# Graph message passing and layer normalisation, then a top-2 expert layer

A Trainium2 kernel in raw Bass, and a series of changes to it. Each change is traced through the code, then its result is given.

The kernel handles 16 graphs of 512 nodes as 8 pairs, each pair being `Q` = 8 blocks of 128 nodes. Every engine runs `pair_steps`, and step `n` works on pair `n` (loads and "A" statistics), pair `n - 1` (normalised nodes and messages), pair `n - 2` (residual and "B" statistics) and pair `n - 3` (routing and scatter to DRAM). A second loop, `tile_steps`, then takes tiles of 512 scattered rows through the two expert matrices, which are held as high and low halves. Counting semaphores order all hand-overs between engines, and buffers such as `row`, `row16` and `upd` have two copies chosen by `q`.

## The inputs

The reference program's inputs, by name, type and shape:

~~~text
x: float32 [16, 512, 128]
adj: int32 [16, 512, 512]
L0_gnn_W_msg: float32 [128, 128]
L0_gnn_W_upd: float32 [128, 128]
L0_gnn_bias: float32 [128]
L0_ffn_Wr: float32 [128, 8]
L0_ffn_br: float32 [8]
L0_ffn_ln_g: float32 [8, 128]
L0_ffn_ln_b: float32 [8, 128]
L0_ffn_W1: float32 [8, 128, 512]
L0_ffn_b1: float32 [8, 512]
L0_ffn_W2: float32 [8, 512, 128]
L0_ffn_b2: float32 [8, 128]
~~~

## The kernel

This version passes the check below. Parts that the changes do not touch are left out, as marked.

~~~python
import concourse.bass as bass
from concourse import mybir
from contextlib import ExitStack
def graph_then_experts_kernel(nc, x, adj, W_msg, W_upd, bias, Wr, br, ln_g, ln_b, W1, b1, W2, b2, out):
    fp32, fp16, i32, u32 = mybir.dt.float32, mybir.dt.float16, mybir.dt.int32, mybir.dt.uint32
    ALU = mybir.AluOpType
    ACT = mybir.ActivationFunctionType
    AX = mybir.AxisListType.X
    P = 128
    B, N, D = x.shape
    E, _, HID = W1.shape
    K = 2
    T = N // P
    C = HID // P
    NODES = B * N
    H = B // 2
    Q = 2 * T
    ROWS = 512
    SUB = ROWS // P
    REGION = NODES + ROWS
    TILES = K * NODES // ROWS + E - 1
    SPARE = E * REGION
    RW = D + 1
    NOWHERE = 1 << 20
    EPS = 1e-5
    WSCALE = 64.0
    FAR = 3e38
    rows = nc.dram_tensor("expert_rows", [SPARE + ROWS, RW], fp32, kind="Internal").ap()
    results = nc.dram_tensor("expert_results", [K * NODES, D], fp32, kind="Internal").ap()
    ctx = ExitStack()
    with ctx:
        def sb(name, shape, dt=fp32):
            return ctx.enter_context(nc.sbuf_tensor(name, shape, dt))
        def pb(name, shape, dt=fp32):
            return ctx.enter_context(nc.psum_tensor(name, shape, dt))
        def sem(name):
            return ctx.enter_context(nc.semaphore(name))
# ... lines 38 to 176 left out
        def pair_steps(eng, step):
            for n in range(4):
                step(n, n % 2)
            with eng.Fori(4, H - 1, 2) as n:
                step(n, 0)
                step(n + 1, 1)
            for n in (H, H + 1, H + 2):
                step(n, n % 2)
        def tile_steps(eng, step):
            for n in range(4):
                step(n, n % 2)
            with eng.Fori(4, TILES - 2, 2) as n:
                step(n, 0)
                step(n + 1, 1)
            for n in (TILES - 1, TILES, TILES + 1):
                step(n, n % 2)
        def has(n, lag, count=H):
            return not isinstance(n, int) or 0 <= n - lag < count
        def later(n, least):
            return not isinstance(n, int) or n >= least
        def loaded(eng, name, n, q, each=16):
            eng.wait_ge(s[f"{name}{q}"], each * (n // 2 + 1) if isinstance(n, int) else (n - q) * (each // 2) + each)
        def scattered(p, q):
            return 16 * K * Q * (p // 2) if isinstance(p, int) else 8 * K * Q * (p - q)
        def at(n):
            return slice(n, n + 1) if isinstance(n, int) else bass.ds(n, 1)
        def pair_of(p):
            return slice(2 * p, 2 * p + 2) if isinstance(p, int) else bass.ds(2 * p, 2)
        def pair_x2(p, g=None):
            part = slice(0, Q) if g is None else slice(g * T, (g + 1) * T)
            return x2[:, at(p), part, :].rearrange("p o t d -> p (o t) d")
        def block_x2(p, t):
            return x2[:, at(p), t, :].rearrange("p o d -> p (o d)")
        def graph(tensor, b):
            return tensor[at(b)]
        @block.sync
        def _(sp):
            def step(n, q):
                if has(n, 0):
                    if later(n, 2):
                        sp.wait_ge(s["dvarA"], n - 1)
                    sp.dma_start(x2[:, at(n), :, :].rearrange("p o t d -> p (o t) d"),
                                 x[pair_of(n)].rearrange("g (t p) d -> p (g t) d", p=P)).then_inc(s[f"x_in{q}"], 16)
                    for g in range(2):
                        if later(n, 1):
                            sp.wait_ge(s["adj16"], 2 * n + g - 1)
                        sp.dma_start(adj_int[g][:, :, :], adj[at(2 * n + g)].rearrange("o (t p) n -> p (o t) n", p=P))\
                            .then_inc(s[f"adj_in{g}"], 16)
                if has(n, 3):
                    sp.wait_ge(s["row_low"], 2 * (n - 3) + 2)
                    sp.dma_start(row[1 - q][:, 1, :, 0:D], row[1 - q][:, 0, :, 0:D]).then_inc(s[f"row_copied{1 - q}"], 16)
# ... lines 228 to 230 left out
            for i in range(2):
                sp.dma_start(W1_raw[i], W1.rearrange("e d h -> d e h")[:, 4 * i:4 * i + 4, :]).then_inc(s["w1_in"], 16)
            sp.wait_ge(s["sum_ps"], H)
            for i in range(4):
                sp.dma_start(W2_raw[i], W2.rearrange("e (c h) d -> h (e c) d", h=P)[:, 2 * C * i:2 * C * (i + 1), :])\
                    .then_inc(s["w2_in"], 16)
            sp.wait_ge(s["const_pool"], 1)
            sp.wait_ge(s["free_int"], 1)
# ... lines 239 to 243 left out
            for q in range(2):
                sp.wait_ge(s[f"scattered{q}"], 16 * K * Q * (H // 2))
            sp.wait_ge(s["table"], 1)
            def load_tile(t, q):
                start = sp.value_load(tile_row[0:1, at(t)], min_val=0, max_val=SPARE)
                if later(t, 2):
                    sp.wait_ge(s["tT_ps"], t - 1)
                    sp.wait_ge(s["result_row"], t - 1)
                sp.dma_start(tin[q][:, :, :], rows[bass.ds(start, ROWS), :].rearrange("(s p) w -> p s w", p=P)).then_inc(s[f"tin{q}"], 16)
# ... lines 253 to 261 left out
            def load_results(b, q):
                if later(b, 2):
                    sp.wait_ge(s["first"], b - 1)
                    sp.wait_ge(s["second"], b - 1)
                for k in range(K):
                    sp.dma_start(yk[q][:, k, :, :], graph(by_graph, b)[:, k].rearrange("o p t d -> p (o t) d")).then_inc(s[f"yk{q}"], 16)
# ... lines 268 to 273 left out
        def _(pool):
# ... lines 275 to 303 left out
            def hold(before):
                if later(before, 1):
                    pool.wait_ge(s["held"], before)
                pool.tensor_tensor(held[:, :], ones16[:, 0:1], ones16[:, 0:1], ALU.mult).then_inc(s["held"], 1)
            def scatter(n, q):
                if not has(n, 3):
                    return
                p, q = n - 3, 1 - q
                pool.wait_ge(s["dest"], p + 1)
                loaded(pool, "row_copied", p, q)
                hold(p)
                for k in range(K):
                    for t in range(Q):
                        pool.indirect_dma_start(rows, bass.IndirectOffsetOnAxis(ap=dest[q][:, k, t:t + 1], axis=0),
                                                row[q][:, k, t, :], None).then_inc(s[f"scattered{q}"], 16)
            pair_steps(pool, scatter)
            def send(t, q):
                pool.wait_ge(s["y"], t + 1)
                hold(t + H)
                for u in range(SUB):
                    idx = send_to[q][:, u:u + 1]
                    pool.indirect_dma_start(results, bass.IndirectOffsetOnAxis(ap=idx, axis=0), y[q][:, u, :], None,
                                            bounds_check=K * NODES - 1, oob_is_err=False).then_inc(s[f"sent{q}"], 16)
# ... lines 327 to 331 left out
        def _(pe):
# ... lines 333 to 340 left out
            pe.wait_ge(s["bias_low"], 1)
            pe.wait_ge(s["b1T"], 1)
            def turn_rows(p, g, q):
                pe.wait_ge(s["row_low"], 2 * p + g + 1)
# ... lines 345 to 352 left out
            def turn_nodes(p, g):
                pe.wait_ge(s["xn"], 2 * p + g + 1)
                if g or later(p, 1):
                    pe.wait_ge(s["xnT"], 2 * p + g)
                for t in range(T):
                    last = pe.transpose(ps_xnT[:, t * P:(t + 1) * P], xn[:, g * T + t, :], ident[:, :])
                last.then_inc(s["xnT_ps"], 1)
            def logits(p):
                pe.wait_ge(s["rowT"], 2 * p + 2)
                for t in range(Q):
                    to = ps_logit[:, t * E:(t + 1) * E]
                    high, low = (rowT[:, part, t * P:(t + 1) * P] for part in range(2))
                    pe.matmul(to, high, Wrh[:, :], start=True, stop=False)
                    pe.matmul(to, high, Wrl[:, :], start=False, stop=False)
                    last = pe.matmul(to, low, Wrh[:, :], start=False, stop=True)
                last.then_inc(s["logit_ps"], 1)
            def messages(p, g):
                pe.wait_ge(s["xnT"], 2 * p + g + 1)
                if later(p, 1):
                    pe.wait_ge(s["msg_low"], 2 * p + g - 1)
                for t in range(T):
                    a = g * N + t * P
                    last = pe.matmul(ps_msg[g][:, t * D:(t + 1) * D], xnT[:, a:a + P], Wm_sb[:, :], start=True, stop=True)
                last.then_inc(s["msg_ps"], 1)
# ... lines 377 to 386 left out
            def rank(p):
                pe.wait_ge(s["member"], p + 1)
                pe.matmul(ps_rank[:, :], earlier[:, :], member[:, :, :].rearrange("p t e -> p (t e)"), start=True, stop=False)
                for k in range(1, Q):
                    pe.matmul(ps_rank[:, k * E:Q * E], ones16[:, :], member[:, 0:Q - k, :].rearrange("p t e -> p (t e)"),
                              start=False, stop=(k == Q - 1))
                for t in range(Q):
                    last = pe.matmul(ps_placed[:, :], ones16[:, :], member[:, t, :], start=(t == 0), stop=(t == Q - 1))
                last.then_inc(s["rank_ps"], 1)
# ... lines 396 to 406 left out
            def degrees(p, q):
                for g in range(2):
                    for j in range(T):
                        for i in range(T):
                            last = pe.matmul(ps_deg[:, g * T + j:g * T + j + 1], adj16[q][g][:, i, j * P:(j + 1) * P],
                                             ones16[:, 0:1], start=(i == 0), stop=(i == T - 1))
                last.then_inc(s["sum_ps"], 1)
            def step(n, q):
                for g in range(2):
                    if has(n, 3):
                        turn_rows(n - 3, g, 1 - q)
                    if has(n, 1):
                        turn_nodes(n - 1, g)
                if has(n, 3):
                    if has(n, 2):
                        pe.wait_ge(s["degw"], n - 1)
                    logits(n - 3)
                if has(n, 1):
                    messages(n - 1, 0)
                    messages(n - 1, 1)
                    updates(n - 1, 0)
                    updates(n - 1, 1)
                if has(n, 3):
                    rank(n - 3)
                if has(n, 1):
                    neighbours(n - 1, 0, 1 - q)
                    neighbours(n - 1, 1, 1 - q)
                    if has(n, 3):
                        pe.wait_ge(s["pos"], n - 2)
                        pe.wait_ge(s["free_row"], n - 2)
                    elif has(n, 2):
                        pe.wait_ge(s["degw"], n - 1)
                    degrees(n - 1, 1 - q)
            pair_steps(pe, step)
            pe.wait_ge(s["w1_in"], 32)
            pe.wait_ge(s["free_row"], H)
            for e in range(E):
# ... lines 444 to 447 left out
            pe.wait_ge(s["table"], 1)
            pe.wait_ge(s["h_bias"], 1)
            pe.wait_ge(s["upd"], B)
            pe.wait_ge(s["rowT"], B)
# ... lines 452 to 454 left out
            def expert(t):
                return pe.value_load(tile_expert[0:1, at(t)], min_val=0, max_val=E - 1)
# ... lines 457 to 465 left out
            def hidden(t, q, e):
                pe.wait_ge(s["tT"], t + 1)
                for c in range(C):
                    if c % 2 == 0 and later(t, 1):
                        pe.wait_ge(s["gel"], 2 * t + c // 2 - 1)
                    w = bass.ds(e * HID + c * P, P)
                    high, low = tT[q][:, 0, :], tT[q][:, 1, :]
                    pe.matmul(ps_h[c], W1h[:, w], high, start=True, stop=False)
                    pe.matmul(ps_h[c], W1h[:, w], low, start=False, stop=False)
                    pe.matmul(ps_h[c], W1l[:, w], high, start=False, stop=True).then_inc(s["h_ps"], 1)
            def output(t, q, e):
                if later(t, 2):
                    pe.wait_ge(s["y"], t - 1)
                for u in range(SUB):
                    to = ps_y[q][:, u * D:(u + 1) * D]
                    for c in range(C):
                        if u == 0 and c % 2 == 0:
                            pe.wait_ge(s["gell"], 2 * t + c // 2 + 1)
                        w = bass.ds(e * C * D + c * D, D)
                        gh = gelh[q][:, c, u * P:(u + 1) * P]
                        gl = gell[q][:, c, u * P:(u + 1) * P]
                        pe.matmul(to, gh, W2h[:, w], start=(c == 0), stop=False)
                        pe.matmul(to, gh, W2l[:, w], start=False, stop=False)
                        last = pe.matmul(to, gl, W2h[:, w], start=False, stop=(c == C - 1))
                last.then_inc(s["y_ps"], 1)
            def tile_step(n, q):
                if has(n, -1, TILES):
                    turn(n + 1, 1 - q)
                if has(n, 0, TILES):
                    hidden(n, q, expert(n))
                if has(n, 1, TILES):
                    output(n - 1, 1 - q, expert(n - 1))
# ... lines 498 to 500 left out
        def _(act):
            for dst, src in gain_loads[0:3] + const_loads:
                act.dma_start(dst, src).then_inc(s["const_in"], 16)
            act.wait_ge(s["gbT_ps"], 1)
            act.mul(gain[:, :], ps_rowT[:, 0:E], WSCALE).then_inc(s["gain"], 1)
            act.activation(offset[:, :], ps_rowT[:, E:2 * E], ACT.Copy).then_inc(s["offset"], 1)
            act.activation(b1T[:, :], ps_rowT[:, 2 * E:2 * E + E * C], ACT.Copy).then_inc(s["b1T"], 1)
            act.wait_ge(s["const_pool"], 1)
            act.wait_ge(s["gain"], 1)
            def nodes(p, g):
                act.wait_ge(s["shiftA"], p + 1)
                if later(p, 1):
                    act.wait_ge(s["xnT_ps"], 2 * p + g - 1)
                for t in range(g * T, (g + 1) * T):
                    last = act.activation(xn[:, t, :], block_x2(p, t), ACT.Identity, bias=shiftA[:, t:t + 1],
                                          scale=rs["A"][:, t:t + 1])
                last.then_inc(s["xn"], 1)
            def turned_rows(p, g):
                act.wait_ge(s["rowT_ps"], 2 * p + g + 1)
                if g == 0 and later(p, 1):
                    act.wait_ge(s["logit_ps"], p)
                act.activation(rowT[:, :, g * N:(g + 1) * N], ps_rowT[:, :].bitcast(fp16).rearrange("p (a n) -> p a n", a=2), ACT.Copy)\
                   .then_inc(s["rowT"], 1)
            def turned_nodes(p, g):
                act.wait_ge(s["xnT_ps"], 2 * p + g + 1)
                if g == 0 and later(p, 1):
                    act.wait_ge(s["upd_ps"], 2 * p)
                act.activation(xnT[:, g * N:(g + 1) * N], ps_xnT[:, :], ACT.Copy).then_inc(s["xnT"], 1)
            def convert(p, g, q):
                act.wait_ge(s[f"adj_in{g}"], 16 * (p + 1))
                if later(p, 2):
                    act.wait_ge(s["sum_ps"], p - 1)
                act.activation(adj16[q][g][:, :, :], adj_int[g][:, :, :], ACT.Copy).then_inc(s["adj16"], 1)
            def root(p, w):
                act.wait_ge(s[f"dvar{w}"], p + 1)
                if later(p, 1):
                    act.wait_ge(s[f"rs{w}"], p)
                act.activation(sd[w][:, :], dvar[w][:, :], ACT.Sqrt, scale=1.0 / D, bias=eps_col[:, :]).then_inc(s[f"sd{w}"], 1)
            def root2(p, q):
                act.wait_ge(s["dvar2"], p + 1)
                act.activation(sd2[q][:, :], dvar2[:, :], ACT.Sqrt, scale=1.0 / D, bias=eps_col[:, :]).then_inc(s["sd2"], 1)
            def high_messages(p, g, q):
                part = slice(g * T, (g + 1) * T)
                act.wait_ge(s["msg_ps"], 2 * p + g + 1)
                act.activation(msgh[q][:, part, :], ps_msg[g][:, :].rearrange("p (t d) -> p t d", t=T), ACT.Copy)\
                   .then_inc(s["msg_high"], 1)
            def updates(p, g, q):
                part = slice(g * T, (g + 1) * T)
                act.wait_ge(s["upd_ps"], 2 * p + g + 1)
                if g == 0 and later(p, 2):
                    act.wait_ge(s["summed"], p - 1)
                act.activation(upd[q][:, part, :], ps_upd[:, :].rearrange("p (t d) -> p t d", t=T), ACT.Copy).then_inc(s["upd"], 1)
            def high_rows(p, q):
                for g in range(2):
                    part = slice(g * T, (g + 1) * T)
                    act.wait_ge(s["row32"], 2 * p + g + 1)
                    if g == 0 and later(p, 2):
                        act.wait_ge(s[f"scattered{q}"], scattered(p, q))
                    act.activation(row16[q][:, part, 0:D], row32[:, part, :], ACT.Copy).then_inc(s["row_high"], 1)
            def step(n, q):
                if has(n, 1):
                    nodes(n - 1, 0)
                if has(n, 3):
                    turned_rows(n - 3, 0)
                if has(n, 1):
                    nodes(n - 1, 1)
                    turned_nodes(n - 1, 0)
                if has(n, 3):
                    turned_rows(n - 3, 1)
                if has(n, 1):
                    turned_nodes(n - 1, 1)
                if has(n, 0):
                    convert(n, 0, q)
                if has(n, 1):
                    high_messages(n - 1, 0, 1 - q)
                    high_messages(n - 1, 1, 1 - q)
                if has(n, 2):
                    root(n - 2, "B")
                if has(n, 1):
                    updates(n - 1, 0, 1 - q)
                if has(n, 2):
                    root2(n - 2, q)
                if has(n, 1):
                    updates(n - 1, 1, 1 - q)
                if has(n, 0):
                    convert(n, 1, q)
                    root(n, "A")
                if has(n, 2):
                    high_rows(n - 2, q)
            pair_steps(act, step)
            act.wait_ge(s["w1_in"], 32)
            for e in range(E):
                last = act.activation(W1h[:, e * HID:(e + 1) * HID], W1_raw[e // 4][:, e % 4, :], ACT.Copy, scale=gain[:, e:e + 1])
            last.then_inc(s["w1h"], 1)
            act.wait_ge(s["w2_in"], 64)
            for i in range(4):
                last = act.mul(W2h[:, i * 2 * HID:(i + 1) * 2 * HID], W2_raw[i][:, :, :].rearrange("p a d -> p (a d)"), WSCALE)
            last.then_inc(s["w2h"], 1)
            act.wait_ge(s["member"], H)
            act.activation(ex[:, :], margin[:, :, :].rearrange("p b t -> p (b t)"), ACT.Exp).then_inc(s["ex"], 1)
            act.wait_ge(s["h_bias"], 1)
            act.wait_ge(s["table"], 1)
            def turned(t, q):
                act.wait_ge(s["tT_ps"], t + 1)
                if later(t, 2):
                    act.wait_ge(s["h_ps"], C * (t - 1))
                act.activation(tT[q][:, :, :].rearrange("p a r -> p (a r)"), ps_tT[q], ACT.Copy).then_inc(s["tT"], 1)
            def gelu(t, q):
                e = act.value_load(tile_expert[0:1, at(t)], min_val=0, max_val=E - 1)
                for c in range(C):
                    act.wait_ge(s["h_ps"], C * t + c + 1)
                    if c % 2 == 0 and later(t, 2):
                        act.wait_ge(s["gell"], 2 * (t - 2) + c // 2 + 1)
                    last = act.activation(gel[q][:, c, :], ps_h[c], ACT.Gelu, bias=h_bias[:, bass.ds(e * C + c, 1)],
                                          scale=1.0 / WSCALE)
                    if c % 2:
                        last.then_inc(s["gel"], 1)
            def tile_step(n, q):
                if has(n, -1, TILES):
                    turned(n + 1, 1 - q)
                if has(n, 0, TILES):
                    gelu(n, q)
# ... lines 623 to 625 left out
            def weighted_second(b, q):
                loaded(act, "yk", b, q, 16 * K)
                if later(b, 2):
                    act.wait_ge(s["total"], b - 1)
                for t in range(T):
                    last = act.activation(second[q][:, t, :], yk[q][:, 1, t, :], ACT.Copy, scale=weight[:, 1, at(b * T + t)])
                last.then_inc(s["second"], 1)
            def store(b, q):
                act.wait_ge(s["total"], b + 1)
                act.dma_start(graph(out, b).rearrange("o (t p) d -> p (o t) d", p=P), total[q][:, :, :]).then_inc(s[f"stored{q}"], 16)
            def pair(b):
                weighted_second(b + 1, 1)
                store(b, 0)
                weighted_second(b + 2, 0)
                store(b + 1, 1)
            weighted_second(0, 0)
            pair(0)
            with act.Fori(2, B - 3, 2) as b:
                pair(b)
            weighted_second(B - 1, 1)
            store(B - 2, 0)
            store(B - 1, 1)
            for q in range(2):
                act.wait_ge(s[f"stored{q}"], 16 * (B // 2))
        @block.vector
        def _(dve):
            dve.wait_ge(s["const_pool"], 1)
            dve.wait_ge(s["const_in"], 16 * (3 + len(const_loads)))
            dve.tensor_copy(Wrh[:, :], Wr_sb[:, :]).then_inc(s["wr_high"], 1)
            dve.tensor_copy(bias_h[:, :], bias_row[:, :]).then_inc(s["bias_high"], 1)
            dve.wait_ge(s["wr_high"], 1)
            dve.tensor_tensor(Wrl[:, :], Wr_sb[:, :], Wrh[:, :], ALU.subtract).then_inc(s["wr_low"], 1)
            dve.wait_ge(s["bias_high"], 1)
            dve.tensor_tensor(bias_l[:, :], bias_row[:, :], bias_h[:, :], ALU.subtract).then_inc(s["bias_low"], 1)
            def wide(a, n=E):
                return a.unsqueeze(2).to_broadcast([P, Q, n])
            def block_stats(p, w, q, blocks):
                dve.wait_ge(s["bias_low"], 1)
                if w == "B":
                    dve.wait_ge(s["x2"], 2 * p + 2)
                else:
                    loaded(dve, "x_in", p, q)
                for t in blocks:
                    last = dve.bn_stats(stats[w][:, t, :], block_x2(p, t))
                last.then_inc(s[f"bn{w}"], 1)
            def both_halves(p, w, waits):
                dve.wait_ge(s[f"bn{w}"], waits)
                dve.tensor_tensor(gap[w][:, :], stats[w][:, :, 1], stats[w][:, :, 4], ALU.subtract)
                dve.tensor_tensor(spread[w][:, :], stats[w][:, :, 2], stats[w][:, :, 5], ALU.add)
                dve.tensor_tensor(mean2[w][:, :], stats[w][:, :, 1], stats[w][:, :, 4], ALU.add).then_inc(s[f"level{w}"], 1)
            def gap_square(p, w):
                dve.wait_ge(s[f"level{w}"], p + 1)
                dve.scalar_tensor_tensor(gap_sq[w][:, :], gap[w][:, :], D / 4.0, gap[w][:, :], ALU.mult, ALU.mult)\
                   .then_inc(s[f"gap_sq{w}"], 1)
            def variance(p, w):
                dve.wait_ge(s[f"gap_sq{w}"], p + 1)
                dve.tensor_tensor(dvar[w][:, :], gap_sq[w][:, :], spread[w][:, :], ALU.add).then_inc(s[f"dvar{w}"], 1)
            def inverse(p, w):
                dve.wait_ge(s[f"sd{w}"], p + 1)
                dve.reciprocal(rs[w][:, :], sd[w][:, :]).then_inc(s[f"rs{w}"], 1)
            def shift(p):
                dve.wait_ge(s["rsA"], p + 1)
                dve.scalar_tensor_tensor(shiftA[:, :], mean2["A"][:, :], -0.5, rs["A"][:, :], ALU.mult, ALU.mult)\
                   .then_inc(s["shiftA"], 1)
            def low_rows(p, g, q):
                part = slice(g * T, (g + 1) * T)
                dve.wait_ge(s["row_high"], 2 * p + g + 1)
                dve.tensor_tensor(row16[q][:, part, D:2 * D], row32[:, part, :], row16[q][:, part, 0:D], ALU.subtract)\
                   .then_inc(s["row_low"], 1)
            def result_places(p, q):
                dve.tensor_copy(row[q][:, :, :, D:RW].bitcast(i32).rearrange("p k t a -> p k (t a)"),
                                result_rows[:, at(p), :, :].rearrange("p o k t -> p (o k) t"))
            def degree_floor(p):
                dve.wait_ge(s["sum_ps"], p + 1)
                dve.tensor_scalar(degm[:, :], ps_deg[:, :], 1.0, None, ALU.max).then_inc(s["degm"], 1)
            def degree_inverse(p):
                dve.wait_ge(s["degm"], p + 1)
                dve.reciprocal(degr[:, :], degm[:, :]).then_inc(s["degr"], 1)
            def degree_weight(p):
                dve.wait_ge(s["degr"], p + 1)
                dve.scalar_tensor_tensor(degw[:, :], ps_deg[:, :], 0.0, degr[:, :], ALU.is_gt, ALU.mult).then_inc(s["degw"], 1)
            def add_messages(p, q):
                dve.wait_ge(s["degw"], p + 1)
                dve.wait_ge(s["upd"], 2 * p + 2)
                for t in range(Q):
                    last = dve.scalar_tensor_tensor(summed[:, t, :], ps_sum[t // T][:, (t % T) * D:(t % T + 1) * D], degw[:, t:t + 1],
                                                    upd[q][:, t, :], ALU.mult, ALU.add)
                last.then_inc(s["summed"], 1)
            def residual(p):
                dve.wait_ge(s["summed"], p + 1)
                for g in range(2):
                    dve.scalar_tensor_tensor(pair_x2(p, g), summed[:, g * T:(g + 1) * T, :], 0.0, pair_x2(p, g), ALU.max, ALU.add)\
                       .then_inc(s["x2"], 1)
            def biased_logits_a(p, q):
                dve.wait_ge(s["logit_ps"], p + 1)
                dve.tensor_tensor(lg0[:, :, :], ps_logit[:, :].rearrange("p (t e) -> p t e", t=Q), wide(sd2[q][:, :]), ALU.mult)\
                   .then_inc(s["lg0"], 1)
            def biased_logits_b(p):
                dve.wait_ge(s["lg0"], p + 1)
                dve.tensor_tensor(lg[:, :, :], lg0[:, :, :], br_all[:, :].unsqueeze(1).to_broadcast([P, Q, E]), ALU.add)\
                   .then_inc(s["lg"], 1)
            def largest(p, k):
                logits, ready = ((lg, "lg"), (lg2, "lg2"))[k]
                dve.wait_ge(s[ready], p + 1)
                dve.tensor_reduce(top[:, k, :], logits[:, :, :], AX, ALU.max).then_inc(s[f"top{k + 1}"], 1)
            def hits(p, k):
                dve.wait_ge(s[f"top{k + 1}"], p + 1)
                dve.tensor_tensor(hit[k][:, :, :], (lg, lg2)[k][:, :, :], wide(top[:, k, :]), ALU.is_equal).then_inc(s[f"hit{k + 1}"], 1)
            def keys(p, k):
                dve.wait_ge(s[f"hit{k + 1}"], p + 1)
                dve.scalar_tensor_tensor(key[k][:, :, :], hit[k][:, :, :], -float(E), expert_no8[:, :, :], ALU.mult, ALU.add)\
                   .then_inc(s[f"key{k + 1}"], 1)
            def choose(p, k):
                dve.wait_ge(s[f"key{k + 1}"], p + 1)
                dve.tensor_reduce(chosen[k][:, :], key[k][:, :, :], AX, ALU.min).then_inc(s[f"chosen{k + 1}"], 1)
            def mark(p, k):
                dve.wait_ge(s[f"chosen{k + 1}"], p + 1)
                dve.tensor_tensor(onehot[:, k, :, :], expert_no[:, :, :], wide(chosen[k][:, :]), ALU.is_equal)\
                   .then_inc(s[f"onehot{k + 1}"], 1)
            def without_first(p):
                dve.wait_ge(s["onehot1"], p + 1)
                dve.scalar_tensor_tensor(lg2[:, :, :], onehot[:, 0, :, :], -FAR, lg[:, :, :], ALU.mult, ALU.add)\
                   .then_inc(s["lg2"], 1)
            def members(p):
                dve.tensor_tensor(margin[:, at(p), :].rearrange("p o t -> p (o t)"), top[:, 1, :], top[:, 0, :], ALU.subtract)
                dve.wait_ge(s["onehot2"], p + 1)
                dve.tensor_tensor(member[:, :, :], onehot[:, 0, :, :], onehot[:, 1, :, :], ALU.add).then_inc(s["member"], 1)
            def low_messages(p, g, q):
                part = slice(g * T, (g + 1) * T)
                dve.wait_ge(s["msg_high"], 2 * p + g + 1)
                dve.tensor_tensor(msgl[q][:, part, :], ps_msg[g][:, :].rearrange("p (t d) -> p t d", t=T), msgh[q][:, part, :],
                                  ALU.subtract).then_inc(s["msg_low"], 1)
            def inner_a(p):
                dve.wait_ge(s["rsB"], p + 1)
                dve.tensor_tensor(half_out[:, :], dvar["B"][:, :], rs["B"][:, :], ALU.mult).then_inc(s["half_out"], 1)
            def inner_b(p):
                dve.wait_ge(s["half_out"], p + 1)
                dve.tensor_tensor(dvar2[:, :], half_out[:, :], rs["B"][:, :], ALU.mult).then_inc(s["dvar2"], 1)
            def places(p):
                dve.wait_ge(s["rank_ps"], p + 1)
                dve.tensor_tensor(pos[:, :, :], ps_rank[:, :].rearrange("p (t e) -> p t e", t=Q),
                                  free_row[:, :].unsqueeze(1).to_broadcast([P, Q, E]), ALU.add).then_inc(s["pos"], 1)
            def pick(p):
                dve.wait_ge(s["pos"], p + 1)
                dve.tensor_tensor(free_row[:, :], free_row[:, :], ps_placed[:, :], ALU.add).then_inc(s["free_row"], 1)
                dve.tensor_tensor(picked[:, :, :, :], onehot[:, :, :, :],
                                  pos[:, :, :].unsqueeze(1).to_broadcast([P, K, Q, E]), ALU.mult).then_inc(s["picked"], 1)
            def destinations(p, q):
                dve.wait_ge(s["picked"], p + 1)
                with nc.allow_low_precision(reason="summed in float32: one whole number under 2 ** 24, and zeros"):
                    dve.tensor_reduce(dest[q][:, :, :], picked[:, :, :, :], AX, ALU.add).then_inc(s["dest"], 1)
            def rows_a(p, q):
                dve.wait_ge(s["sd2"], p + 1)
                dve.reciprocal(rs2[:, :], sd2[q][:, :]).then_inc(s["rs2"], 1)
                dve.tensor_scalar(meanB[:, :], mean2["B"][:, :], 0.5, None, ALU.mult)
            def rows_b(p):
                dve.wait_ge(s["rs2"], p + 1)
                dve.tensor_tensor(rsBoth[:, :], rs["B"][:, :], rs2[:, :], ALU.mult).then_inc(s["rsBoth"], 1)
            def rows_c(p):
                dve.wait_ge(s["rsBoth"], p + 1)
                for g in range(2):
                    for t in range(g * T, (g + 1) * T):
                        last = dve.tensor_scalar(row32[:, t, :], block_x2(p, t), meanB[:, t:t + 1], rsBoth[:, t:t + 1],
                                                 ALU.subtract, ALU.mult)
                    last.then_inc(s["row32"], 1)
            def step(n, q):
                ahead, first, second, third = has(n, 0), has(n, 1), has(n, 2), has(n, 3)
                if first:
                    inverse(n - 1, "A")
                if third:
                    low_rows(n - 3, 0, 1 - q)
                if first:
                    shift(n - 1)
                if third:
                    low_rows(n - 3, 1, 1 - q)
                    result_places(n - 3, 1 - q)
                if second:
                    degree_floor(n - 2)
                    degree_inverse(n - 2)
                    degree_weight(n - 2)
                    add_messages(n - 2, q)
                    residual(n - 2)
                if ahead:
                    block_stats(n, "A", q, (0, 1, 2, 3))
                if third:
                    biased_logits_a(n - 3, 1 - q)
                if second:
                    block_stats(n - 2, "B", q, (0, 1))
                if third:
                    biased_logits_b(n - 3)
                if second:
                    block_stats(n - 2, "B", q, (2, 3))
                if third:
                    largest(n - 3, 0)
                if second:
                    block_stats(n - 2, "B", q, (4, 5))
                if third:
                    hits(n - 3, 0)
                if second:
                    block_stats(n - 2, "B", q, (6, 7))
                if third:
                    keys(n - 3, 0)
                if second:
                    both_halves(n - 2, "B", 4 * (n - 2) + 4)
                if third:
# ... lines 831 to 838 left out
                    without_first(n - 3)
                if first:
                    low_messages(n - 1, 0, 1 - q)
                if third:
                    largest(n - 3, 1)
                if first:
                    low_messages(n - 1, 1, 1 - q)
                if third:
                    hits(n - 3, 1)
                if second:
                    inverse(n - 2, "B")
                if third:
                    keys(n - 3, 1)
                if second:
                    inner_a(n - 2)
                if third:
                    choose(n - 3, 1)
                if second:
                    inner_b(n - 2)
                if third:
                    mark(n - 3, 1)
                if third:
                    members(n - 3)
                if ahead:
                    block_stats(n, "A", q, (4, 5, 6, 7))
                if second:
                    rows_a(n - 2, q)
                if ahead:
                    both_halves(n, "A", 2 * n + 2)
                if second:
                    rows_b(n - 2)
                if ahead:
                    gap_square(n, "A")
                if third:
                    places(n - 3)
                if ahead:
                    variance(n, "A")
                if third:
                    pick(n - 3)
                if second:
                    rows_c(n - 2)
                if third:
                    destinations(n - 3, 1 - q)
            pair_steps(dve, step)
            dve.wait_ge(s["free_row"], H)
            dve.tensor_copy(free_int[:, :], free_row[0:1, :]).then_inc(s["free_int"], 1)
            dve.scalar_tensor_tensor(count[:, :], expert_no[0:1, 0, :], -float(REGION), free_row[0:1, :], ALU.mult, ALU.add)\
               .then_inc(s["cnt"], 1)
            dve.wait_ge(s["cnt"], 1)
# ... lines 888 to 891 left out
            dve.wait_ge(s["ntile"], 1)
            dve.tensor_tensor(prod[:, :, :], ntile[:, :].unsqueeze(1).to_broadcast([1, E, E]), upto[:, :, :], ALU.mult)\
               .then_inc(s["prod"], 1)
            dve.tensor_scalar(jump[:, :], ntile[:, :], -float(ROWS), float(REGION), ALU.mult, ALU.add).then_inc(s["jump"], 1)
            dve.wait_ge(s["prod"], 1)
            dve.tensor_reduce(tile_end[:, :], prod[:, :, :], AX, ALU.add).then_inc(s["tile_end"], 1)
# ... lines 898 to 902 left out
            dve.tensor_reduce(t_expert[:, :], past[:, :, :], AX, ALU.add).then_inc(s["t_expert"], 1)
            dve.tensor_tensor(moved[:, :, :], past[:, :, :], jump[:, :].unsqueeze(1).to_broadcast([1, TILES, E]), ALU.mult)\
               .then_inc(s["moved"], 1)
            dve.wait_ge(s["moved"], 1)
            dve.tensor_reduce(t_row[:, :], moved[:, :, :], AX, ALU.add).then_inc(s["t_row0"], 1)
            dve.wait_ge(s["t_row0"], 1)
            dve.scalar_tensor_tensor(t_row[:, :], tile_no[:, :, 0], float(ROWS), t_row[:, :], ALU.mult, ALU.add)\
               .then_inc(s["t_row1"], 1)
            dve.wait_ge(s["t_row1"], 1)
            dve.tensor_scalar(tile_expert[:, :], t_expert[:, :], float(E - 1), None, ALU.min)
            dve.tensor_scalar(tile_row[:, :], t_row[:, :], float(SPARE), None, ALU.min).then_inc(s["table"], 1)
            dve.wait_ge(s["w1h"], 1)
            for e in range(E):
                last = dve.scalar_tensor_tensor(W1l[:, e * HID:(e + 1) * HID], W1_raw[e // 4][:, e % 4, :], gain[:, e:e + 1],
                                                W1h[:, e * HID:(e + 1) * HID], ALU.mult, ALU.subtract)
            last.then_inc(s["w1l"], 1)
            dve.wait_ge(s["w2h"], 1)
            for i in range(4):
                part = slice(i * 2 * HID, (i + 1) * 2 * HID)
                last = dve.scalar_tensor_tensor(W2l[:, part], W2_raw[i][:, :, :].rearrange("p a d -> p (a d)"), WSCALE, W2h[:, part],
                                                ALU.mult, ALU.subtract)
            last.then_inc(s["w2l"], 1)
            dve.wait_ge(s["hb_ps"], 1)
            dve.wait_ge(s["b1T"], 1)
            dve.tensor_tensor(h_bias[:, :], ps_hb[:, :], b1T[:, :], ALU.add).then_inc(s["h_bias"], 1)
            dve.wait_ge(s["ex"], 1)
            dve.tensor_scalar(ex1[:, :], ex[:, :], 1.0, None, ALU.add).then_inc(s["ex1"], 1)
            dve.wait_ge(s["ex1"], 1)
            dve.reciprocal(weight[:, 0, :], ex1[:, :]).then_inc(s["wt0"], 1)
            dve.wait_ge(s["wt0"], 1)
            dve.tensor_tensor(weight[:, 1, :], weight[:, 0, :], ex[:, :], ALU.mult).then_inc(s["weight"], 1)
            def note(t, q):
                loaded(dve, "tin", t, q)
                dve.tensor_copy(result_row[:, at(t), :].rearrange("p o u -> p (o u)"),
                                tin[q][:, :, D:RW].bitcast(u32).rearrange("p u a -> p (u a)")).then_inc(s["result_row"], 1)
            def split(t, q):
                for half in range(2):
                    part = slice(half * (C // 2), (half + 1) * (C // 2))
                    dve.wait_ge(s["gel"], 2 * t + half + 1)
                    dve.tensor_copy(gelh[q][:, part, :], gel[q][:, part, :]).then_inc(s["gelh"], 1)
                    dve.wait_ge(s["gelh"], 2 * t + half + 1)
                    dve.tensor_tensor(gell[q][:, part, :], gel[q][:, part, :], gelh[q][:, part, :], ALU.subtract)\
                       .then_inc(s["gell"], 1)
            def finish(t, q):
                e = dve.value_load(tile_expert[0:1, at(t)], min_val=0, max_val=E - 1)
                dve.wait_ge(s["y_ps"], t + 1)
                if later(t, 2):
                    dve.wait_ge(s[f"sent{q}"], 16 * SUB * (t // 2) if isinstance(t, int) else 8 * SUB * (t - q))
                dve.tensor_copy(send_to[q][:, :], result_row[:, at(t), :].rearrange("p o u -> p (o u)"))
# ... lines 952 to 954 left out
            def tile_step(n, q):
                if has(n, 2, TILES):
                    finish(n - 2, q)
                if has(n, -1, TILES):
                    note(n + 1, 1 - q)
                if has(n, 0, TILES):
                    split(n, q)
# ... lines 962 to 984 left out
_INS = ["x", "adj", "L0_gnn_W_msg", "L0_gnn_W_upd", "L0_gnn_bias", "L0_ffn_Wr", "L0_ffn_br", "L0_ffn_ln_g", "L0_ffn_ln_b",
        "L0_ffn_W1", "L0_ffn_b1", "L0_ffn_W2", "L0_ffn_b2"]
def kernel(**inputs):
# ... lines 988 to 993 left out
    for name in _INS:
        a = _np.ascontiguousarray(inputs[name])
        arrays[f"in_{name}_dram"] = a
        args.append(nc.dram_tensor(f"in_{name}_dram", a.shape, _mybir.dt.from_np(a.dtype), kind="ExternalInput").ap())
    args.append(nc.dram_tensor("out_dram", (16, 512, 128), _mybir.dt.float32, kind="ExternalOutput").ap())
# ... lines 999 to 1002 left out
~~~

## The check

Each version is built for the chip and then run in the instruction-level simulator with its race detector on. The run must end, and the outputs must be finite and agree with the reference within bounds. A version can fail by a data race (a PSUM bank conflict among them), a semaphore race, a deadlock, NaN or inf, wrong values, a read of memory that it has not written, or a refusal by the build. The simulator fills memory that was never written with NaN and refuses most reads of bytes that still belong to an earlier tile.

## Change 1, to the kernel above

~~~diff
--- before.py
+++ after.py
@@ -783,11 +783,10 @@
                 dve.tensor_tensor(rsBoth[:, :], rs["B"][:, :], rs2[:, :], ALU.mult).then_inc(s["rsBoth"], 1)
             def rows_c(p):
                 dve.wait_ge(s["rsBoth"], p + 1)
-                for g in range(2):
-                    for t in range(g * T, (g + 1) * T):
-                        last = dve.tensor_scalar(row32[:, t, :], block_x2(p, t), meanB[:, t:t + 1], rsBoth[:, t:t + 1],
-                                                 ALU.subtract, ALU.mult)
-                    last.then_inc(s["row32"], 1)
+                for t in range(Q):
+                    last = dve.tensor_scalar(row32[:, t, :], block_x2(p, t), meanB[:, t:t + 1], rsBoth[:, t:t + 1],
+                                             ALU.subtract, ALU.mult)
+                last.then_inc(s["row32"], 1)
             def step(n, q):
                 ahead, first, second, third = has(n, 0), has(n, 1), has(n, 2), has(n, 3)
                 if first:
~~~

The change makes `rows_c` write all `Q` blocks of `row32` in one loop and increment the semaphore `row32` once per pair, after the last block. Two things are to be checked: whether every block of `row32` is written before `high_rows` reads it, and whether the semaphore `row32` reaches each count `2 * p + g + 1` that `high_rows` waits for.

`rows_c` writes blocks 0 to 7 of `row32` in order and attaches its increment to the write of block 7. The Trainium skill's page on PSUM states that the Vector queue is strict FIFO and that an increment attached to an engine instruction fires on its completion. A count of 1 therefore covers all eight blocks of pair 0, and the first half that `high_rows` reads is written.

`rows_c(0)`, in Vector step 2, brings `row32` to 1. In its step 2 the Scalar engine runs `high_rows(0, 0)`: `g` = 0 asks for 1, passes and brings `row_high` to 1; `g` = 1 asks for 2. The next increment of `row32` is `rows_c(1)`, near the end of Vector step 3.

Vector step 3 passes `inverse(2, "A")`, because `root(2, "A")` precedes `high_rows` in Scalar step 2, and passes `low_rows(0, 0, 0)`. Then `low_rows(0, 1, 0)` asks for `row_high` at 2, which comes from the stopped `g` = 1 copy. The Scalar engine waits for the Vector engine and the Vector engine for the Scalar engine: a deadlock.

Verdict: it deadlocks.

Result: the version deadlocked.

~~~text
DeadlockException: Deadlock detected!
simulate(): machine quiescent with 11 timeline(s) still parked — deadlock:
  Core 0: ACT waits for DVE, DVE waits for ACT.
  The program has branches, so an instruction said to be still to come may never run.
  Core 0: ACT is stuck at I-3498 (Activation, kernel.py:559): row32 (Sem152) is 1 and must be >= 2. DVE I-4648 (TensorScalarPtr, kernel.py:787) would add 1, but comes 81 instructions after I-4526, where DVE is stuck; 4 more instructions would add to it.
  Core 0: DVE is stuck at I-4526 (TensorTensor, kernel.py:693): row_high (Sem153) is 1 and must be >= 2. ACT I-3498 (Activation, kernel.py:559) would add 1, but ACT is stuck at it; 10 more instructions would add to it.
[cut]
~~~

## Change 2, to the kernel above

~~~diff
--- before.py
+++ after.py
@@ -689,7 +689,7 @@
                    .then_inc(s["shiftA"], 1)
             def low_rows(p, g, q):
                 part = slice(g * T, (g + 1) * T)
-                dve.wait_ge(s["row_high"], 2 * p + g + 1)
+                dve.wait_ge(s["row_high"], p + 1)
                 dve.tensor_tensor(row16[q][:, part, D:2 * D], row32[:, part, :], row16[q][:, part, 0:D], ALU.subtract)\
                    .then_inc(s["row_low"], 1)
             def result_places(p, q):
@@ -783,11 +783,10 @@
                 dve.tensor_tensor(rsBoth[:, :], rs["B"][:, :], rs2[:, :], ALU.mult).then_inc(s["rsBoth"], 1)
             def rows_c(p):
                 dve.wait_ge(s["rsBoth"], p + 1)
-                for g in range(2):
-                    for t in range(g * T, (g + 1) * T):
-                        last = dve.tensor_scalar(row32[:, t, :], block_x2(p, t), meanB[:, t:t + 1], rsBoth[:, t:t + 1],
-                                                 ALU.subtract, ALU.mult)
-                    last.then_inc(s["row32"], 1)
+                for t in range(Q):
+                    last = dve.tensor_scalar(row32[:, t, :], block_x2(p, t), meanB[:, t:t + 1], rsBoth[:, t:t + 1],
+                                             ALU.subtract, ALU.mult)
+                last.then_inc(s["row32"], 1)
             def step(n, q):
                 ahead, first, second, third = has(n, 0), has(n, 1), has(n, 2), has(n, 3)
                 if first:
@@ -805,8 +804,6 @@
                     degree_weight(n - 2)
                     add_messages(n - 2, q)
                     residual(n - 2)
-                if ahead:
-                    block_stats(n, "A", q, (0, 1, 2, 3))
                 if third:
                     biased_logits_a(n - 3, 1 - q)
                 if second:
@@ -857,6 +854,8 @@
                     inner_b(n - 2)
                 if third:
                     mark(n - 3, 1)
+                if ahead:
+                    block_stats(n, "A", q, (0, 1, 2, 3))
                 if third:
                     members(n - 3)
                 if ahead:
~~~

The change makes `rows_c` increment `row32` once per pair, makes `low_rows` wait for `row_high` at `p + 1`, and moves the first `block_stats` call for "A" to just before `members`. Two things are to be checked: whether `row32` reaches the counts `high_rows` waits for, and whether `row_high` at `p + 1` means `high_rows` has written the half of `row16` that `low_rows` reads.

`rows_c(0)`, in Vector step 2, brings `row32` to 1. `high_rows(0, 0)` in Scalar step 2 still waits for `2 * p + g + 1`: `g` = 0 asks for 1 and passes, while `g` = 1 asks for 2. The second increment is that of `rows_c(1)`, near the end of Vector step 3, so the copy into blocks 4 to 7 of `row16[0]` cannot start before then.

The `g` = 0 copy alone brings `row_high` to 1. In Vector step 3, `low_rows(0, 0, 0)` and `low_rows(0, 1, 0)` both ask for `p + 1` = 1 and both pass. The second subtracts `row16[q][:, part, 0:D]` with `part` = `slice(4, 8)`. No copy of `high_rows` has touched that range of buffer 0, and this is the first pair to use it. The read is of unwritten memory.

A second fault lies further on: `biased_logits_a(0, 0)` needs `logits(0)`, which needs `rowT` from Scalar step 3, behind the stopped copy. The read precedes it in Vector step 3 and is met first.

Verdict: it reads memory that it has not written, or goes out of bounds.

Result: the version read memory that it had not written, or went out of bounds.

~~~text
RuntimeError: Attempt to read data for sbuf tensor row0 (id: 53) accessed memory that's uninitialized
~~~

## Change 3, to the kernel above

~~~diff
--- before.py
+++ after.py
@@ -551,12 +551,10 @@
                     act.wait_ge(s["summed"], p - 1)
                 act.activation(upd[q][:, part, :], ps_upd[:, :].rearrange("p (t d) -> p t d", t=T), ACT.Copy).then_inc(s["upd"], 1)
             def high_rows(p, q):
-                for g in range(2):
-                    part = slice(g * T, (g + 1) * T)
-                    act.wait_ge(s["row32"], 2 * p + g + 1)
-                    if g == 0 and later(p, 2):
-                        act.wait_ge(s[f"scattered{q}"], scattered(p, q))
-                    act.activation(row16[q][:, part, 0:D], row32[:, part, :], ACT.Copy).then_inc(s["row_high"], 1)
+                act.wait_ge(s["row32"], p + 1)
+                if later(p, 2):
+                    act.wait_ge(s[f"scattered{q}"], scattered(p, q))
+                act.activation(row16[q][:, :, 0:D], row32[:, :, :], ACT.Copy).then_inc(s["row_high"], 1)
             def step(n, q):
                 if has(n, 1):
                     nodes(n - 1, 0)
@@ -689,7 +687,7 @@
                    .then_inc(s["shiftA"], 1)
             def low_rows(p, g, q):
                 part = slice(g * T, (g + 1) * T)
-                dve.wait_ge(s["row_high"], 2 * p + g + 1)
+                dve.wait_ge(s["row_high"], p + 1)
                 dve.tensor_tensor(row16[q][:, part, D:2 * D], row32[:, part, :], row16[q][:, part, 0:D], ALU.subtract)\
                    .then_inc(s["row_low"], 1)
             def result_places(p, q):
@@ -783,11 +781,10 @@
                 dve.tensor_tensor(rsBoth[:, :], rs["B"][:, :], rs2[:, :], ALU.mult).then_inc(s["rsBoth"], 1)
             def rows_c(p):
                 dve.wait_ge(s["rsBoth"], p + 1)
-                for g in range(2):
-                    for t in range(g * T, (g + 1) * T):
-                        last = dve.tensor_scalar(row32[:, t, :], block_x2(p, t), meanB[:, t:t + 1], rsBoth[:, t:t + 1],
-                                                 ALU.subtract, ALU.mult)
-                    last.then_inc(s["row32"], 1)
+                for t in range(Q):
+                    last = dve.tensor_scalar(row32[:, t, :], block_x2(p, t), meanB[:, t:t + 1], rsBoth[:, t:t + 1],
+                                             ALU.subtract, ALU.mult)
+                last.then_inc(s["row32"], 1)
             def step(n, q):
                 ahead, first, second, third = has(n, 0), has(n, 1), has(n, 2), has(n, 3)
                 if first:
@@ -805,8 +802,6 @@
                     degree_weight(n - 2)
                     add_messages(n - 2, q)
                     residual(n - 2)
-                if ahead:
-                    block_stats(n, "A", q, (0, 1, 2, 3))
                 if third:
                     biased_logits_a(n - 3, 1 - q)
                 if second:
@@ -857,6 +852,8 @@
                     inner_b(n - 2)
                 if third:
                     mark(n - 3, 1)
+                if ahead:
+                    block_stats(n, "A", q, (0, 1, 2, 3))
                 if third:
                     members(n - 3)
                 if ahead:
~~~

The change makes `rows_c` and `high_rows` each signal once per pair, sets the waits on `row32` and `row_high` to `p + 1`, and moves the first "A" `block_stats` call to just before `members`. Two things are to be checked: whether those waits cover all of `row32` and `row16` that their readers use, and whether `bnA` still reaches `2 * n + 2` before `both_halves` reads `stats["A"]`.

`rows_c(p)` writes eight blocks of `row32` and increments on the eighth; the Vector queue is strict FIFO, as the Trainium skill's page on PSUM states, so count `p + 1` covers them all. `high_rows(p, q)` waits for that count, copies all eight blocks in one activation and increments `row_high` once, to `p + 1`. Both `low_rows` calls wait for `p + 1`, so each half of `row16` they read is written. `row_low` still rises twice per pair, as the sync engine's `2 * (n - 3) + 2` needs. `rows_c(p + 1)` follows both calls, so `high_rows(p)` has read `row32` before it is overwritten.

`bnA` rises at the moved call and at the call for blocks 4 to 7, both above `both_halves(n, "A", 2 * n + 2)`: two per step, eight blocks written. The data wait is met too, because the load of pair `n` asks for `dvarA` at `n - 1`, reached in Vector step `n - 2`. The Scalar results used before `mark(n - 3, 1)`, such as `root(n - 2, "B")`, precede `root(n, "A")` in the Scalar stream, so no circle forms.

Verdict: it passes the check.

Result: the version passed the check.
